# Re-division of the PSUM banks between the attention scores and the shared work rotation, with the semaphore counts, tail weight turning and FFN outputs that depend on it

A Trainium2 kernel in raw Bass, reviewed for correctness before it was run.

## The reference

~~~python
import numpy as np
import jax
import jax.numpy as jnp
def _softmax(x, axis=-1):
    return jax.nn.softmax(x, axis=axis)
def _gelu(x):
    return jax.nn.gelu(x, approximate=True)
def _silu(x):
    return jax.nn.silu(x)
def _sigmoid(x):
    return jax.nn.sigmoid(x)
def _layernorm(x, axis=-1, eps=1e-05):
    m = jnp.mean(x, axis=axis, keepdims=True)
    v = jnp.var(x, axis=axis, keepdims=True)
    return (x - m) / jnp.sqrt(v + eps)
def _scatter_add(tgt, idx, src, axis=0):
    return tgt.at[idx].add(src)
def _segment_sum(src, seg, n):
    return jax.ops.segment_sum(src, seg, n)
kernel_name = 'mk_seq_postln_d1_jaxref_r8_70a0e4'
def setup_inputs(seed: int=0):
    np.random.seed(seed)
    _w = jnp.asarray
    def _L0_attn_setup():
        import jax, jax.numpy as jnp
        import numpy as np
        B, S, D_MODEL = (2, 256, 128)
        NUM_HEADS, ATTN_DIM = (16, 64)
        key = jax.random.key(seed)
        ks = jax.random.split(key, 9)
        scale = 1.0 / np.sqrt(D_MODEL)
        states = jax.random.normal(ks[0], (B, S, D_MODEL), dtype=jnp.float32)
        Wq = jax.random.normal(ks[1], (D_MODEL, NUM_HEADS * ATTN_DIM), dtype=jnp.float32) * scale
        bq = jnp.zeros((NUM_HEADS * ATTN_DIM,), dtype=jnp.float32)
        Wk = jax.random.normal(ks[2], (D_MODEL, NUM_HEADS * ATTN_DIM), dtype=jnp.float32) * scale
        bk = jnp.zeros((NUM_HEADS * ATTN_DIM,), dtype=jnp.float32)
        Wv = jax.random.normal(ks[3], (D_MODEL, NUM_HEADS * ATTN_DIM), dtype=jnp.float32) * scale
        bv = jnp.zeros((NUM_HEADS * ATTN_DIM,), dtype=jnp.float32)
        Wo = jax.random.normal(ks[4], (NUM_HEADS * ATTN_DIM, D_MODEL), dtype=jnp.float32) * scale
        bo = jnp.zeros((D_MODEL,), dtype=jnp.float32)
        return {'states': states, 'Wq': Wq, 'bq': bq, 'Wk': Wk, 'bk': bk, 'Wv': Wv, 'bv': bv, 'Wo': Wo, 'bo': bo}
    _L0_attn_in = _L0_attn_setup()
    def _L0_ffn_setup():
        import jax, jax.numpy as jnp
        import numpy as np
        E, D, F = (8, 128, 512)
        B, S = (4, 256)
        def _layernorm(x, g, b, eps=1e-05):
            mu = jnp.mean(x, axis=-1, keepdims=True)
            var = jnp.var(x, axis=-1, keepdims=True)
            return (x - mu) * jax.lax.rsqrt(var + eps) * g + b
        key = jax.random.key(seed)
        ks = jax.random.split(key, 5)
        return {'input_features': jax.random.normal(ks[0], (B, S, D), jnp.float32), 'centroids': jax.random.normal(ks[1], (E, D), jnp.float32) * 0.1, 'ln_g': jnp.ones((E, D), jnp.float32), 'ln_b': jnp.zeros((E, D), jnp.float32), 'w1': jax.random.normal(ks[2], (E, F, D), jnp.float32) * (1.0 / np.sqrt(D).astype(np.float32)), 'b1': jnp.zeros((E, F), jnp.float32), 'w2': jax.random.normal(ks[3], (E, D, F), jnp.float32) * (1.0 / np.sqrt(F).astype(np.float32)), 'b2': jnp.zeros((E, D), jnp.float32)}
    _L0_ffn_in = _L0_ffn_setup()
    _d = {'L0_attn_states': _L0_attn_in['states'], 'L0_attn_Wq': _L0_attn_in['Wq'], 'L0_attn_bq': _L0_attn_in['bq'], 'L0_attn_Wk': _L0_attn_in['Wk'], 'L0_attn_bk': _L0_attn_in['bk'], 'L0_attn_Wv': _L0_attn_in['Wv'], 'L0_attn_bv': _L0_attn_in['bv'], 'L0_attn_Wo': _L0_attn_in['Wo'], 'L0_attn_bo': _L0_attn_in['bo'], 'L0_ffn_centroids': _L0_ffn_in['centroids'], 'L0_ffn_ln_g': _L0_ffn_in['ln_g'], 'L0_ffn_ln_b': _L0_ffn_in['ln_b'], 'L0_ffn_w1': _L0_ffn_in['w1'], 'L0_ffn_b1': _L0_ffn_in['b1'], 'L0_ffn_w2': _L0_ffn_in['w2'], 'L0_ffn_b2': _L0_ffn_in['b2']}
    _x0 = _d['L0_attn_states']
    _d['L0_attn_states'] = jax.random.normal(jax.random.fold_in(jax.random.key(seed), 1), (8, 256, 128), dtype=_x0.dtype)
    del _x0
    return _d
def reference(L0_attn_states, L0_attn_Wq, L0_attn_bq, L0_attn_Wk, L0_attn_bk, L0_attn_Wv, L0_attn_bv, L0_attn_Wo, L0_attn_bo, L0_ffn_centroids, L0_ffn_ln_g, L0_ffn_ln_b, L0_ffn_w1, L0_ffn_b1, L0_ffn_w2, L0_ffn_b2):
    def _L0_attn_ref(states, Wq, bq, Wk, bk, Wv, bv, Wo, bo):
        import jax, jax.numpy as jnp
        import numpy as np
        B, S, D_MODEL = (2, 256, 128)
        NUM_HEADS, ATTN_DIM = (16, 64)
        b, s, _ = states.shape
        h, d = (NUM_HEADS, ATTN_DIM)
        def proj(W, bias):
            y = jnp.tanh(states @ W + bias)
            return y.reshape(b, s, h, d).transpose(0, 2, 1, 3)
        q, k, v = (proj(Wq, bq), proj(Wk, bk), proj(Wv, bv))
        alpha = jnp.einsum('bhqd,bhkd->bhqk', q, k) / jnp.sqrt(jnp.float32(d))
        causal = jnp.tril(jnp.ones((s, s), dtype=bool))
        alpha = jnp.where(causal, alpha, jnp.finfo(jnp.float32).min)
        alpha = jax.nn.softmax(alpha, axis=-1)
        ctx = jnp.einsum('bhqk,bhkd->bhqd', alpha, v)
        ctx = ctx.transpose(0, 2, 1, 3).reshape(b, s, h * d)
        return jnp.tanh(ctx @ Wo + bo)
    def _L0_ffn_ref(input_features, centroids, ln_g, ln_b, w1, b1, w2, b2):
        import jax, jax.numpy as jnp
        import numpy as np
        E, D, F = (8, 128, 512)
        B, S = (4, 256)
        def _layernorm(x, g, b, eps=1e-05):
            mu = jnp.mean(x, axis=-1, keepdims=True)
            var = jnp.var(x, axis=-1, keepdims=True)
            return (x - mu) * jax.lax.rsqrt(var + eps) * g + b
        Bf, Sf, Df = input_features.shape
        x = input_features.reshape(-1, Df)
        aff = x @ centroids.T
        assign = jnp.argmax(aff, axis=1)
        order = jnp.argsort(assign)
        xs = x[order]
        es = assign[order]
        alpha = jax.nn.sigmoid(jnp.take_along_axis(aff[order], es[:, None], axis=1))
        nE = centroids.shape[0]
        y = jnp.zeros_like(xs)
        for e in range(nE):
            h = _layernorm(xs, ln_g[e], ln_b[e])
            h = jax.nn.relu(h @ w1[e].T + b1[e])
            ye = xs + h @ w2[e].T + b2[e]
            y = y + jnp.where((es == e)[:, None], ye, 0.0)
        out_sorted = alpha * y + (1.0 - alpha) * xs
        inv = jnp.argsort(order)
        return out_sorted[inv].reshape(Bf, Sf, Df)
    x = L0_attn_states
    x = _layernorm(x + _L0_attn_ref(x, L0_attn_Wq, L0_attn_bq, L0_attn_Wk, L0_attn_bk, L0_attn_Wv, L0_attn_bv, L0_attn_Wo, L0_attn_bo), axis=-1)
    x = _layernorm(x + _L0_ffn_ref(x, L0_ffn_centroids, L0_ffn_ln_g, L0_ffn_ln_b, L0_ffn_w1, L0_ffn_b1, L0_ffn_w2, L0_ffn_b2), axis=-1)
    return x
_drawn_inputs = setup_inputs
def setup_inputs(seed=0):
    import zlib
    import numpy as np
    out = dict(_drawn_inputs(seed))
    spreads = {'L0_attn_bq': (0.0, 0.335),
     'L0_attn_bk': (0.0, 0.464),
     'L0_attn_bv': (0.0, 0.1),
     'L0_attn_bo': (0.0, 0.1),
     'L0_ffn_ln_g': (1.0, 0.2),
     'L0_ffn_ln_b': (0.0, 0.274),
     'L0_ffn_b1': (0.0, 0.282),
     'L0_ffn_b2': (0.0, 0.1)}
    factors = {}
    for name, (base, spread) in spreads.items():
        noise = np.random.default_rng([zlib.crc32(name.encode()), seed]).standard_normal(out[name].shape)
        drawn = base * np.exp(spread * noise) if base else spread * noise
        out[name] = jnp.asarray(drawn.astype(out[name].dtype))
    for name, factor in factors.items():
        out[name] = (out[name] * factor).astype(out[name].dtype)
    return out
~~~

## The kernel before

This version passed the check below.

Parts that the change does not touch are left out, as marked.

~~~python
import math
from contextlib import ExitStack
import concourse.bass as bass
from concourse import mybir
from concourse.alu_op_type import AluOpType as ALU
ACT = mybir.ActivationFunctionType
AX = mybir.AxisListType
F32 = mybir.dt.float32
F32R = mybir.dt.float32r
BF16 = mybir.dt.bfloat16
F16 = mybir.dt.float16
I32 = mybir.dt.int32
U32 = mybir.dt.uint32
P = 128
EPS = 1e-5
BLOCK_TILES = 4
BLOCK = BLOCK_TILES * P
PAD_TILES = 8
ROW = P + 4
ALPHA, TOKEN, MEAN, RSTD = P, P + 1, P + 2, P + 3
LOADS = 8
RING = 4
PROB_FACTOR = 16.0
VALUE_FACTOR = 4096.0
def work_plan(first):
    plan = []
    for i in range(8):
        if i == 0:
            plan.append(("xT", 0))
        plan += [("q", i), ("k", i)]
        if i == 3 and not first:
            plan.append(("proj", 0))
        if i >= 3 or not first:
            plan.append(("ctxT", i))
        if i == 1:
            plan += [("v", u) for u in range(4)]
        if 2 <= i <= 5:
            plan.append(("v", i + 2))
        if not first:
            plan += {4: [("attn", 0)], 5: [("x1T", 0)], 6: [("aff", 0)], 7: [("rank", 0)]}.get(i, [])
    return plan
TAIL_PLAN = [("ctxT", 0), ("ctxT", 1), ("ctxT", 2), ("proj", 0), ("attn", 0), ("x1T", 0), ("aff", 0),
             ("rank", 0), ("count", 0)]
def attention_moe(nc, x, Wq, bq, Wk, bk, Wv, bv, Wo, bo, cen, ln_g, ln_b, w1, b1, w2, b2, out):
    B, S, D = x.shape
    HD = Wq.shape[1]
    E, F, _ = w1.shape
    N = B * S
    DH = 64
    C = HD // P
    BLOCKS = N // BLOCK
    FK = F // P
    TILES = N // P + E
    DV = DH + 1
    WBC = F + FK + 2
    SLOTS = E * N + PAD_TILES * P
    assert (S, D, DH * 2, C, BLOCK) == (2 * P, P, P, 8, 2 * S) and TILES % LOADS == 0
    slots = nc.dram_tensor("slots", [SLOTS, ROW], F32, kind="Internal").ap()
    x_rows = x.rearrange("b s d -> (b s) d")
    out_rows = out.rearrange("b s d -> (b s) d")
    with ExitStack() as ctx:
        def sb(name, shape, dt=F32):
            return ctx.enter_context(nc.sbuf_tensor(name, shape, dt))
        def sem(name):
            return ctx.enter_context(nc.semaphore(name))
        ps_scores = ctx.enter_context(nc.psum_tensor("ps_scores", [P, 4, 512], F32))
        ps_ctx = ctx.enter_context(nc.psum_tensor("ps_ctx", [P, 2, 512], F32))
        ps_work = ctx.enter_context(nc.psum_tensor("ps_work", [P, 2, 512], F32))
        ident = sb("ident", [P, P])
        seen_keys = sb("seen_keys", [P, P])
        before = sb("before", [P, P], BF16)
        ones = sb("ones", [P, P], BF16)
        ones_rows = sb("ones_rows", [64, P], F32R)
        region = sb("region", [P, E])
        expert_ids = sb("expert_ids", [P, E])
        thresholds = sb("thresholds", [P, 16])
        upto = sb("upto", [P, E, E])
        tile_ids = sb("tile_ids", [P, TILES])
        fill = sb("fill", [P, ROW])
        small_rows = sb("small_rows", [P, P])
# ... lines 81 to 84 left out
        x_res = sb("x_res", [P, BLOCK_TILES, D])
        xT_hi = sb("xT_hi", [P, BLOCK], F32R)
        xT_lo = sb("xT_lo", [P, BLOCK], F32R)
        w_hi = [sb(f"w_hi{n}", [P, HD], F32R) for n in range(4)]
        w_lo = [sb(f"w_lo{n}", [P, HD], F32R) for n in range(4)]
# ... lines 90 to 162 left out
        memset_done = sem("memset_done")
        x_loaded = sem("x_loaded")
        xres_loaded = sem("xres_loaded")
        wproj_loaded = [sem(f"wproj_loaded{n}") for n in range(4)]
        small_loaded = sem("small_loaded")
        wffn_loaded = sem("wffn_loaded")
        small_turned = sem("small_turned")
        small_ready = sem("small_ready")
        slots_filled = sem("slots_filled")
        wproj_split = sem("wproj_split")
        pool_step = sem("pool_step")
        dve_step = sem("dve_step")
        work_filled = [sem(f"work_filled{b}") for b in range(2)]
        work_drained = [sem(f"work_drained{b}") for b in range(2)]
        scores_ready = sem("scores_ready")
        exp_done = sem("exp_done")
        probs_masked = sem("probs_masked")
        p_hi_ready = sem("p_hi_ready")
        probs_ready = sem("probs_ready")
        v_split = sem("v_split")
        ctx_ready = sem("ctx_ready")
        ctx_normed = sem("ctx_normed")
        y_ready = sem("y_ready")
        var_ready = sem("var_ready")
        rstd_ready = sem("rstd_ready")
        mvout_ready = sem("mvout_ready")
        sdout_ready = sem("sdout_ready")
        x1_ready = sem("x1_ready")
# ... lines 191 to 197 left out
        turned = sem("turned")
        turn_drained = sem("turn_drained")
        table_ready = sem("table_ready")
        slots_loaded = [sem(f"slots_loaded{n}") for n in range(LOADS)]
# ... lines 202 to 204 left out
        rs3_ready = sem("rs3_ready")
        nrm_ready = sem("nrm_ready")
        twice_ready = sem("twice_ready")
        nT_filled = sem("nT_filled")
        hin_ready = sem("hin_ready")
        h_filled = sem("h_filled")
        hT_ready = sem("hT_ready")
        f_filled = sem("f_filled")
        f_drained = sem("f_drained")
        fin_ready = sem("fin_ready")
        stored = [sem(f"stored{n}") for n in range(LOADS)]
        first_plan, steady_plan = work_plan(True), work_plan(False)
        assert len(first_plan) % 2 == 0 and len(steady_plan) % 2 == 0
        def work(s, kind, i=0):
            if isinstance(s, str):
                plan, base = TAIL_PLAN, (len(first_plan) + (BLOCKS - 1) * len(steady_plan)) // 2
            elif isinstance(s, int) and s == 0:
                plan, base = first_plan, 0
            else:
                plan, base = steady_plan, (s - 1) * (len(steady_plan) // 2) + len(first_plan) // 2
            k = plan.index((kind, i))
            return k % 2, base + (k // 2 + 1)
        def wait(eng, s, value):
            if isinstance(value, int) and value <= 0:
                return
            eng.wait_ge(s, value)
        BQ, BK, BO, B1, LG, LB, CEN = 0, C, 2 * C, 2 * C + 1, 2 * C + 1 + E * FK, 2 * C + 1 + E * FK + E, 2 * C + 1 + E * FK + 2 * E
        SMALL = CEN + E
        N_SMALL = 7
        block = ctx.enter_context(nc.Block())
        @block.sync
        def _(sp):
            def x_tiles(s):
                return x_rows[bass.ds(s * BLOCK, BLOCK), :].rearrange("(t p) d -> p t d", p=P)
            sp.dma_start(x_in[:], x_tiles(0)).then_inc(x_loaded, 16)
            for n, w in enumerate((Wq, Wk, Wv)):
                sp.dma_start(stage[:, n * HD:(n + 1) * HD], w).then_inc(wproj_loaded[n], 16)
            sp.dma_start(stage[:, 3 * HD:4 * HD].rearrange("p (c d) -> p c d", c=C),
                         Wo.rearrange("(c p) d -> p c d", p=P)).then_inc(wproj_loaded[3], 16)
            sp.wait_ge(exp_done, 2)
            sp.dma_start(w1n[:].rearrange("p (e k) d -> p e k d", e=E),
                         w1.rearrange("e (k p) d -> p e k d", p=P)).then_inc(wffn_loaded, 16)
# ... lines 247 to 256 left out
            def body(s):
                b, n = work(s - 1, "xT")
                sp.wait_ge(work_drained[b], n)
                sp.dma_start(x_in[:], x_tiles(s)).then_inc(x_loaded, 16)
                wait(sp, y_ready, s - 1)
# ... lines 262 to 268 left out
            sp.wait_ge(scattered, 16 * BLOCKS * BLOCK_TILES)
            sp.wait_ge(turn_drained, 2 * E)
            for j in range(TILES):
                row = sp.value_load(table[0:1, 1, j:j + 1], min_val=0, max_val=SLOTS - P)
# ... lines 273 to 280 left out
        def _(pool):
            count = [0]
            def link(ins):
                count[0] += 1
                ins.then_inc(pool_step, 1)
                pool.wait_ge(pool_step, count[0])
            pool.memset(small_rows[:], 0.0).then_inc(memset_done, 1)
            link(pool.memset(fill[:], 0.0))
# ... lines 289 to 314 left out
            pool.nop().then_inc(consts_ready, 1)
            def mask(g, par):
                for part, (start, end, step) in enumerate(((0, 2 * BLOCK, S), (2 * BLOCK, 3 * BLOCK, P))):
                    pool.wait_ge(exp_done, 2 * g + part + 1)
                    v = probs[:, par, start:end].rearrange("p (n q) -> p n q", q=step)[:, :, 0:P]
                    pool.tensor_tensor(v, v, seen_keys[:].unsqueeze(1).broadcast_to([P, 4, P]),
# ... lines 321 to 358 left out
        def _(act):
            def tanh_qk(s, i):
                par = i % 2
                for kind, dst, base in (("q", qT, BQ), ("k", kT, BK)):
                    b, n = work(s, kind, i)
                    act.wait_ge(work_filled[b], n)
                    act.activation(dst[:, par, :], ps_work[:, b, :], ACT.Tanh,
                                   bias=small[:, base + i:base + i + 1]).then_inc(work_drained[b], 1)
            def tanh_v(s, u):
                b, n = work(s, "v", u)
                act.wait_ge(work_filled[b], n)
                wait(act, v_split, 8 * s + u - 1)
                act.activation(v32[:, u % 2, :], ps_work[:, b, :], ACT.Tanh).then_inc(work_drained[b], 1)
            def high_probs(g, par):
                for part, cols in enumerate((slice(0, 2 * BLOCK), slice(2 * BLOCK, 3 * BLOCK))):
                    act.wait_ge(probs_masked, 2 * g + part + 1)
                    act.copy(p_hi[:, par, cols], probs[:, par, cols]).then_inc(p_hi_ready, 1)
            def exp_scores(g, par):
                act.wait_ge(scores_ready, g + 1)
                ps = ps_scores[:].rearrange("p (h z) c -> p h z c", h=2)
                act.activation(probs[:, par, 0:2 * BLOCK].rearrange("p (h c) -> p h c", h=2), ps[:, :, 0, :],
                               ACT.Exp, scale=DH ** -0.5, bias=log_factor[:]).then_inc(exp_done, 1)
                act.activation(probs[:, par, 2 * BLOCK:3 * BLOCK].rearrange("p (h c) -> p h c", h=2),
                               ps[:, :, 1, 0:S], ACT.Exp, scale=DH ** -0.5, bias=log_factor[:]).then_inc(exp_done, 1)
            def tanh_out(s):
                b, n = work(s, "proj")
                act.wait_ge(work_filled[b], n)
                act.activation(aT[:], ps_work[:, b, :], ACT.Tanh, bias=small[:, BO:BO + 1]).then_inc(work_drained[b], 1)
            def copy_x1T(s):
                b, n = work(s, "x1T")
                act.wait_ge(work_filled[b], n)
                act.copy(x1T[:], ps_work[:, b, :]).then_inc(work_drained[b], 1)
            def exp_gate(blk):
                act.wait_ge(top_ready, blk + 1)
                act.activation(exp_neg[:], top[:, :, 0:1], ACT.Exp, scale=-1.0).then_inc(expneg_ready, 1)
            def body(s, first=False):
                for i in range(8):
                    if i or not first:
                        exp_scores(8 * s - 1 + i, (i + 1) % 2)
                    tanh_qk(s, i)
                    if i == 3 and not first:
                        tanh_out(s)
                    if i or not first:
                        high_probs(8 * s - 1 + i, (i + 1) % 2)
                    if i == 1:
# ... lines 404 to 411 left out
            act.wait_ge(memset_done, 1)
            for row, n, src in ((BQ, C, bq.rearrange("(c p) -> c p", p=P)), (BK, C, bk.rearrange("(c p) -> c p", p=P)),
                                (BO, 1, bo.rearrange("(c p) -> c p", p=P)), (B1, E * FK, b1.rearrange("e (k p) -> (e k) p", p=P)),
                                (LG, E, ln_g), (LB, E, ln_b), (CEN, E, cen)):
                act.dma_start(small_rows[row:row + n, :], src).then_inc(small_loaded, 16)
            act.dma_start(bv_row, bv.rearrange("(o n) -> o n", o=1)).then_inc(small_loaded, 16)
            act.wait_ge(small_turned, 1)
            act.copy(small[:, 0:SMALL], ps_ctx[:, 0, 0:SMALL]).then_inc(small_ready, 1)
            act.wait_ge(small_ready, 1)
            body(0, True)
            with act.Fori(1, BLOCKS) as s:
                body(s)
            exp_scores(8 * BLOCKS - 1, 1)
            high_probs(8 * BLOCKS - 1, 1)
            wbv = wb[:].rearrange("p (e c) -> p e c", e=E)
            def drain_turned(n):
                act.wait_ge(turned, n + 1)
                dst = wbv[:, n, 0:F] if n < E else w2T[:, (n - E) * F:(n - E + 1) * F]
                act.copy(dst, ps_scores[:, n % 4, :]).then_inc(turn_drained, 1)
            for n in range(8):
                drain_turned(n)
            tanh_out("tail")
            for n in range(8, 12):
                drain_turned(n)
            copy_x1T("tail")
            for n in range(12, 16):
                drain_turned(n)
            exp_gate(BLOCKS - 1)
            def relu(j):
                act.wait_ge(h_filled, j + 1)
                for k in range(FK):
                    act.activation(hT[:, j % 2, k * P:(k + 1) * P], ps_scores[:, j % 2, k * P:(k + 1) * P], ACT.Relu,
                                   bias=wst[:, j % RING, F + k:F + k + 1]).then_inc(hT_ready, 1)
            def twice(j):
                act.wait_ge(slots_loaded[j % LOADS], 16 * (j // LOADS + 1))
                act.mul(xx[:, j % RING, :], xg[:, j % LOADS, 0:D], 2.0).then_inc(twice_ready, 1)
            def deviation(j):
                act.wait_ge(mvout_ready, j + 1)
                act.activation(sd3[:, j % 2, :], mv3[:, j % 2, 1:2], ACT.Sqrt, bias=eps[:]).then_inc(sdout_ready, 1)
            for j in range(TILES + 3):
                if j < TILES:
# ... lines 453 to 457 left out
        def _(dve):
            count = [0]
            def link(ins):
                count[0] = count[0] + 1
                ins.then_inc(dve_step, 1)
                dve.wait_ge(dve_step, count[0])
            dve.wait_ge(consts_ready, 2)
            dve.wait_ge(small_loaded, 16 * (N_SMALL + 1))
            link(dve.tensor_copy(bv_parts[0:1, :], bv_row))
            dve.tensor_tensor(bv_parts[32:33, :], bv_row, bv_parts[0:1, :], ALU.subtract).then_inc(wproj_split, 1)
            for n in range(3):
                dve.wait_ge(wproj_loaded[n], 16)
                src = stage[:, n * HD:(n + 1) * HD]
                link(dve.tensor_copy(w_hi[n][:], src))
                dve.tensor_tensor(w_lo[n][:], src, w_hi[n][:], ALU.subtract).then_inc(wproj_split, 1)
            def split_xT(s):
                b, n = work(s, "xT")
                dve.wait_ge(work_filled[b], n)
                link(dve.tensor_copy(xT_hi[:], ps_work[:, b, :]))
                dve.tensor_tensor(xT_lo[:], ps_work[:, b, :], xT_hi[:], ALU.subtract).then_inc(work_drained[b], 1)
            def normalise(g, par):
                dve.wait_ge(ctx_ready, g + 1)
                c = ps_ctx[:, :, 0:BLOCK_TILES * DV].rearrange("p h (t e) -> p h t e", e=DV)
                link(dve.reciprocal(rden[:], c[:, :, :, DH:DV]))
                dve.tensor_tensor(ctxn[:, par].rearrange("p t h d -> p h t d"), c[:, :, :, 0:DH],
                                  rden[:].broadcast_to([P, 2, BLOCK_TILES, DH]), ALU.mult).then_inc(ctx_normed, 1)
            def low_probs(g, par):
                for part, cols in enumerate((slice(0, 2 * BLOCK), slice(2 * BLOCK, 3 * BLOCK))):
                    dve.wait_ge(p_hi_ready, 2 * g + part + 1)
                    dve.tensor_tensor(p_lo[:, par, cols], probs[:, par, cols], p_hi[:, par, cols],
                                      ALU.subtract).then_inc(probs_ready, 1)
            def split_v(s, u):
                b, n = work(s, "v", u)
                t, heads = u % 4, slice(u // 4 * C, (u // 4 + 1) * C)
                dve.wait_ge(work_drained[b], n)
                src, hi = v32[:, u % 2, :].rearrange("p (h d) -> p h d", d=DH), v_hi[:, t, heads, 0:DH]
                link(dve.tensor_scalar(hi, src, VALUE_FACTOR, None, ALU.mult))
                dve.scalar_tensor_tensor(out=v_lo[:, t, heads, :], in0=src, scalar=VALUE_FACTOR, in1=hi,
                                         op0=ALU.mult, op1=ALU.subtract).then_inc(v_split, 1)
            def split_cT(s, i, c):
                b, n = work(s, "ctxT", i)
                dve.wait_ge(work_filled[b], n)
                link(dve.tensor_copy(cT_hi[:, c, :], ps_work[:, b, :]))
                dve.tensor_tensor(cT_lo[:, c, :], ps_work[:, b, :], cT_hi[:, c, :], ALU.subtract).then_inc(work_drained[b], 1)
            def layer_norm_1(s, blk):
                b, n = work(s, "attn")
                dve.wait_ge(work_filled[b], n)
                dve.wait_ge(xres_loaded, 16 * (blk + 1))
                dve.tensor_tensor(y[:].rearrange("p t d -> p (t d)"), ps_work[:, b, :],
                                  x_res[:].rearrange("p t d -> p (t d)"), ALU.add).then_inc(work_drained[b], 1)
                dve.wait_ge(work_drained[b], n)
                for t in range(BLOCK_TILES):
                    last = dve.bn_stats(stats[:, t, :], y[:, t, :])
# ... lines 511 to 518 left out
                for t in range(BLOCK_TILES):
                    last = dve.tensor_scalar(pay[:, t, 0:D], y[:, t, :], mv[:, t, 0:1], rstd[:, t, :],
                                             ALU.subtract, ALU.mult)
                last.then_inc(x1_ready, 1)
            def inner_stats(blk):
                dve.wait_ge(x1_ready, blk + 1)
# ... lines 525 to 532 left out
            def choose(s, blk):
                b, n = work(s, "aff")
                dve.wait_ge(work_filled[b], n)
                dve.tensor_copy(aff[:].rearrange("p t e -> p (t e)"),
                                ps_work[:, b, 0:BLOCK_TILES * E]).then_inc(work_drained[b], 1)
                dve.wait_ge(work_drained[b], n)
                for t in range(BLOCK_TILES):
                    last = dve.max(top[:, t, :], aff[:, t, :])
                last.then_inc(top_ready, 1)
                dve.wait_ge(top_ready, blk + 1)
                for t in range(BLOCK_TILES):
                    last = dve.max_index(top_at[:, t, :], top[:, t, :], aff[:, t, :])
                link(last)
                link(dve.tensor_copy(top_f[:], top_at[:, :, 0:1]))
                dve.tensor_copy(seen[:, 0, :], seen[:, BLOCK_TILES, :])
                link(dve.tensor_tensor(chosen[:], expert_ids[:].unsqueeze(1).broadcast_to([P, BLOCK_TILES, E]),
                                       top_f[:].broadcast_to([P, BLOCK_TILES, E]), ALU.is_equal))
                for t in range(BLOCK_TILES):
                    link(dve.tensor_tensor(seen[:, t + 1, :], seen[:, t, :], chosen[:, t, :], ALU.add))
                dve.sem_inc(chosen_ready, 1)
            def place(s, blk):
                b, n = work(s, "rank")
                dve.wait_ge(rstd_ready, 2 * blk + 2)
                dve.wait_ge(expneg_ready, blk + 1)
                link(dve.tensor_scalar(exp_one[:], exp_neg[:], 1.0, None, ALU.add))
                dve.reciprocal(pay[:, :, ALPHA:ALPHA + 1], exp_one[:])
                dve.tensor_copy(pay[:].bitcast(I32)[:, :, TOKEN:TOKEN + 1], token_f[:])
                dve.wait_ge(work_filled[b], n)
                dve.tensor_tensor(slot8[:], ps_work[:, b, 0:BLOCK_TILES * E].rearrange("p (t e) -> p t e", e=E),
                                  region[:].unsqueeze(1).broadcast_to([P, BLOCK_TILES, E]),
                                  ALU.add).then_inc(work_drained[b], 1)
                dve.wait_ge(work_drained[b], n)
                link(dve.tensor_tensor(slot8c[:], slot8[:], chosen[:], ALU.mult))
                link(dve.tensor_reduce(slot_f[:], slot8c[:], AX.X, ALU.add))
                dve.tensor_scalar(token_f[:], token_f[:], float(BLOCK), None, ALU.add)
                dve.tensor_copy(slot_i[:].unsqueeze(2), slot_f[:]).then_inc(slot_ready, 1)
            def body(s, first=False):
                for i in range(8):
                    if i == 0:
                        split_xT(s)
                    if i == 2 and first:
                        dve.wait_ge(wproj_loaded[3], 16)
                        src = stage[:, 3 * HD:4 * HD]
                        link(dve.tensor_copy(w_hi[3][:], src))
                        dve.tensor_tensor(w_lo[3][:], src, w_hi[3][:], ALU.subtract).then_inc(wproj_split, 1)
                        dve.wait_ge(small_ready, 1)
                        dve.tensor_copy(cenT[:], small[:, CEN:CEN + E])
# ... lines 580 to 617 left out
            b, n = work("tail", "count")
            dve.wait_ge(work_filled[b], n)
            link(dve.tensor_copy(n_e[:], ps_work[:, b, 0:E]))
            link(dve.tensor_tensor(over[:], n_e[:].unsqueeze(2).broadcast_to([P, E, 16]),
# ... lines 622 to 638 left out
                dve.wait_ge(slots_loaded[q], 16 * (j // LOADS + 1))
                dve.tensor_scalar(nrm[:, j % 2, :], xg[:, q, 0:D], xg[:, q, MEAN:MEAN + 1], xg[:, q, RSTD:RSTD + 1],
                                  ALU.subtract, ALU.mult).then_inc(nrm_ready, 1)
            def scale_in(j):
                p, w = j % 2, wst[:, j % RING, :]
                dve.wait_ge(nT_filled, j + 1)
                dve.wait_ge(wst_loaded[j % RING], 16 * (j // RING + 1))
                dve.tensor_scalar(hin[:, p, :], ps_work[:, p, 0:P], w[:, F + FK:F + FK + 1],
                                  w[:, F + FK + 1:F + FK + 2], ALU.mult, ALU.add).then_inc(hin_ready, 1)
            def add_b2(j):
                e = dve.value_load(table[0:1, 0, j:j + 1], min_val=0, max_val=E - 1)
                dve.wait_ge(f_filled, j + 1)
                dve.tensor_tensor(fy[:, j % 2, :], ps_scores[:, 2 + j % 2, 0:D],
                                  b2_all[:].rearrange("p e d -> p (e d)")[:, bass.ds(e * D, D)],
                                  ALU.add).then_inc(f_drained, 1)
            def residual(j):
                dve.wait_ge(f_drained, j + 1)
                dve.wait_ge(twice_ready, j + 1)
                dve.scalar_tensor_tensor(out=fz[:, j % 2, :], in0=fy[:, j % 2, :],
                                         scalar=xg[:, j % LOADS, ALPHA:ALPHA + 1], in1=xx[:, j % RING, :],
                                         op0=ALU.mult, op1=ALU.add).then_inc(fz_ready, 1)
            def stats_out(j):
                dve.wait_ge(fz_ready, j + 1)
                dve.bn_stats(st3[:, j % 2, :], fz[:, j % 2, :]).then_inc(st3_ready, 1)
            def moments_out(j):
# ... lines 664 to 681 left out
        def _(pe):
            def fill_work(s, kind, i=0):
                b, n = work(s, kind, i)
                wait(pe, work_drained[b], n - 1)
                return b
            def transposes(b, tiles):
                for t in range(BLOCK_TILES):
                    last = pe.transpose(ps_work[:, b, t * P:(t + 1) * P], tiles[t], ident[:])
                last.then_inc(work_filled[b], 1)
            def product3(o, lhs, rhs, start=True, stop=True):
                pe.matmul(o, lhs[0], rhs[0], start=start, stop=False)
                pe.matmul(o, lhs[0], rhs[1], start=False, stop=False)
                return pe.matmul(o, lhs[1], rhs[0], start=False, stop=stop)
            def turn_x(s):
                pe.wait_ge(x_loaded, 16 * (s + 1))
                b = fill_work(s, "xT")
                transposes(b, [x_in[:, t, :] for t in range(BLOCK_TILES)])
            def drained(s, kind, i=0):
                b, n = work(s, kind, i)
                pe.wait_ge(work_drained[b], n)
            def project_qk(s, i):
                if isinstance(s, int) and i == 0:
                    pe.wait_ge(small_ready, 1)
                for w, kind in enumerate(("q", "k")):
# ... lines 706 to 711 left out
                    product3(ps_work[:, b, :], (w_hi[w][:, cols], w_lo[w][:, cols]),
                             (xT_hi[:], xT_lo[:])).then_inc(work_filled[b], 1)
            def project_v(s, u):
                if isinstance(s, int) and u == 0:
                    pe.wait_ge(wproj_split, 4)
                b = fill_work(s, "v", u)
                t, half = u % 4, u // 4
                toks, cols = slice(t * P, (t + 1) * P), slice(half * 512, (half + 1) * 512)
                pe.matmul(ps_work[:, b, :], ones_rows[:], bv_parts[:, cols], start=True, stop=False)
                product3(ps_work[:, b, :], (xT_hi[:, toks], xT_lo[:, toks]), (w_hi[2][:, cols], w_lo[2][:, cols]),
                         start=False).then_inc(work_filled[b], 1)
            def scores(g, par, s, i):
                if isinstance(s, str):
                    for kind in "qk":
                        b, n = work(BLOCKS - 1, kind, 7)
                        pe.wait_ge(work_drained[b], n)
                elif i:
                    drained(s, "q", i - 1)
                    drained(s, "k", i - 1)
                else:
                    drained_before(s)
                wait(pe, exp_done, 2 * g)
                for bb in range(2):
                    o = bb * S
                    for hh in range(2):
                        rows = slice(hh * DH, (hh + 1) * DH)
                        pe.matmul(ps_scores[:, 2 * hh, o:o + S], kT[rows, par, o:o + P], qT[rows, par, o:o + S],
                                  start=True, stop=True)
                for bb in range(2):
                    o = bb * S + P
                    for hh in range(2):
                        rows = slice(hh * DH, (hh + 1) * DH)
                        last = pe.matmul(ps_scores[:, 2 * hh + 1, bb * P:(bb + 1) * P], kT[rows, par, o:o + P],
                                         qT[rows, par, o:o + P], start=True, stop=True)
                last.then_inc(scores_ready, 1)
            def drained_before(s):
                for kind in "qk":
                    k = steady_plan.index((kind, 7)) - len(steady_plan)
                    base = (s - 1) * (len(steady_plan) // 2) + len(first_plan) // 2
                    pe.wait_ge(work_drained[k % 2], base + (k // 2 + 1))
            def contexts(g, par, pair):
                pe.wait_ge(probs_ready, 2 * (g + 1))
                wait(pe, ctx_normed, g)
                for hh in range(2):
                    h = 2 * pair + hh
                    for bb in range(2):
                        first, second = hh * BLOCK + bb * S, 2 * BLOCK + hh * S + bb * P
                        for qt, kt, at in ((0, 0, first), (1, 0, first + P), (1, 1, second)):
                            cols, tok = slice(at, at + P), 2 * bb + kt
                            o = ps_ctx[:, hh, (2 * bb + qt) * DV:(2 * bb + qt + 1) * DV]
                            pe.matmul(o, p_hi[:, par, cols], v_hi[:, tok, h, :], start=(kt == 0), stop=False)
                            pe.matmul(o[:, 0:DH], p_hi[:, par, cols], v_lo[:, tok, h, :], start=False, stop=False)
                            last = pe.matmul(o, p_lo[:, par, cols], v_hi[:, tok, h, :], start=False,
                                             stop=(kt == qt))
                last.then_inc(ctx_ready, 1)
            def turn_ctx(s, i, g, par):
                pe.wait_ge(ctx_normed, g + 1)
                b = fill_work(s, "ctxT", i)
                transposes(b, [ctxn[:, par, t].rearrange("p h d -> p (h d)") for t in range(BLOCK_TILES)])
            def project_out(s):
# ... lines 772 to 776 left out
                for c in range(C):
                    cols = slice(c * P, (c + 1) * P)
                    last = product3(ps_work[:, b, :], (w_hi[3][:, cols], w_lo[3][:, cols]),
                                    (cT_hi[:, c, :], cT_lo[:, c, :]), start=(c == 0), stop=(c == C - 1))
                last.then_inc(work_filled[b], 1)
            def turn_attn(s):
                drained(s, "proj")
# ... lines 784 to 789 left out
            def affinities(s):
                drained(s, "x1T")
                b = fill_work(s, "aff")
                for t in range(BLOCK_TILES):
                    last = pe.matmul(ps_work[:, b, t * E:(t + 1) * E], x1T[:, t * P:(t + 1) * P], cenT[:],
                                     start=True, stop=True)
                last.then_inc(work_filled[b], 1)
            def ranks(s, blk):
                pe.wait_ge(chosen_ready, blk + 1)
# ... lines 799 to 801 left out
                pe.matmul(o, ones[:], seen[:, 0:BLOCK_TILES, :].rearrange("p t e -> p (t e)"), start=False,
                          stop=True).then_inc(work_filled[b], 1)
            def body(s, first=False):
                for i in range(8):
# ... lines 806 to 832 left out
                        if i == 7:
                            ranks(s, s - 1)
            pe.wait_ge(pool_step, 4)
            pe.wait_ge(small_loaded, 16 * (N_SMALL + 1))
            pe.transpose(ps_ctx[:, 0, 0:P], small_rows[:], ident[:]).then_inc(small_turned, 1)
            pe.wait_ge(consts_ready, 2)
            body(0, True)
            pe.wait_ge(wproj_split, 5)
            with pe.Fori(1, BLOCKS) as s:
                body(s)
            def turn_weights(n):
                pe.wait_ge(exp_done, 16 * BLOCKS)
                if n >= 4:
                    pe.wait_ge(turn_drained, n - 3)
                for k in range(FK):
                    src = w1n[:, n * FK + k, :] if n < E else w2n[:, n - E, k * P:(k + 1) * P]
                    last = pe.transpose(ps_scores[:, n % 4, k * P:(k + 1) * P], src, ident[:])
                last.then_inc(turned, 1)
            scores(8 * BLOCKS - 1, 1, "tail", 0)
            contexts(8 * BLOCKS - 2, 0, C - 2)
            turn_ctx("tail", 0, 8 * BLOCKS - 3, 1)
            pe.wait_ge(wffn_loaded, 48)
            contexts(8 * BLOCKS - 1, 1, C - 1)
            turn_ctx("tail", 1, 8 * BLOCKS - 2, 0)
            for n in range(0, 4):
                turn_weights(n)
            turn_ctx("tail", 2, 8 * BLOCKS - 1, 1)
            for n in range(4, 8):
                turn_weights(n)
# ... lines 862 to 870 left out
            b = fill_work("tail", "count")
            pe.matmul(ps_work[:, b, 0:E], ones[:], seen[:, BLOCK_TILES, :], start=True, stop=True).then_inc(work_filled[b], 1)
            def turn_n(j):
                pe.wait_ge(nrm_ready, j + 1)
                if j >= 2:
                    pe.wait_ge(hin_ready, j - 1)
                pe.transpose(ps_work[:, j % 2, 0:P], nrm[:, j % 2, :], ident[:]).then_inc(nT_filled, 1)
            def up(j):
                pe.wait_ge(hin_ready, j + 1)
                if j >= 2:
                    pe.wait_ge(hT_ready, FK * (j - 1))
                for k in range(FK):
                    last = pe.matmul(ps_scores[:, j % 2, k * P:(k + 1) * P], wst[:, j % RING, k * P:(k + 1) * P],
                                     hin[:, j % 2, :], start=True, stop=True)
                last.then_inc(h_filled, 1)
            def down(j):
                e = pe.value_load(table[0:1, 0, j:j + 1], min_val=0, max_val=E - 1)
                pe.wait_ge(hT_ready, FK * (j + 1))
                if j >= 2:
                    pe.wait_ge(f_drained, j - 1)
                for k in range(FK):
                    last = pe.matmul(ps_scores[:, 2 + j % 2, 0:D], hT[:, j % 2, k * P:(k + 1) * P],
                                     w2T[:, bass.ds(e * F + k * P, D)], start=(k == 0), stop=(k == FK - 1))
                last.then_inc(f_filled, 1)
            pe.wait_ge(turn_drained, 2 * E)
            pe.wait_ge(table_ready, 1)
            for j in range(-1, TILES + 1):
                if j + 1 < TILES:
                    turn_n(j + 1)
                if 0 <= j < TILES:
                    up(j)
                if j >= 1:
                    down(j - 1)
_INS = ['L0_attn_states', 'L0_attn_Wq', 'L0_attn_bq', 'L0_attn_Wk', 'L0_attn_bk', 'L0_attn_Wv', 'L0_attn_bv',
        'L0_attn_Wo', 'L0_attn_bo', 'L0_ffn_centroids', 'L0_ffn_ln_g', 'L0_ffn_ln_b', 'L0_ffn_w1', 'L0_ffn_b1',
        'L0_ffn_w2', 'L0_ffn_b2']
_OUTS = [((8, 256, 128), 'float32')]
def kernel(**inputs):
# ... lines 909 to 914 left out
    for name in _INS:
        a = _np.ascontiguousarray(inputs[name])
        arrays[f"in_{name}_dram"] = a
        args.append(nc.dram_tensor(f"in_{name}_dram", a.shape, _mybir.dt.from_np(a.dtype), kind="ExternalInput").ap())
    for i, (shape, dtype) in enumerate(_OUTS):
        dt = _mybir.dt.from_np(_np.dtype(dtype))
        args.append(nc.dram_tensor(f"out_{i}_dram", shape, dt, kind="ExternalOutput").ap())
# ... lines 922 to 926 left out
~~~

## The change

The scores of a head pair fill only three banks' worth of columns, so both heads' second-tile scores are packed into one bank and `ps_scores` shrinks from four banks to three. The freed bank goes to `ps_work`, whose rotation becomes three deep, so TensorE can run further ahead of the ScalarE and VectorE drains. Use counts per bank are now derived from the plans, with `("k", 7)` pinned to bank 0 so that a runtime block index can still name the previous block's last key. The weight turning in the tail and the FFN down-projection are moved onto the new bank layout.

~~~diff
--- before.py
+++ after.py
@@ -40,8 +40,9 @@
             plan += {4: [("attn", 0)], 5: [("x1T", 0)], 6: [("aff", 0)], 7: [("rank", 0)]}.get(i, [])
     return plan
 TAIL_PLAN = [("ctxT", 0), ("ctxT", 1), ("ctxT", 2), ("proj", 0), ("attn", 0), ("x1T", 0), ("aff", 0),
              ("rank", 0), ("count", 0)]
+WORK_BANKS = 3
 def attention_moe(nc, x, Wq, bq, Wk, bk, Wv, bv, Wo, bo, cen, ln_g, ln_b, w1, b1, w2, b2, out):
     B, S, D = x.shape
     HD = Wq.shape[1]
     E, F, _ = w1.shape
@@ -62,11 +63,12 @@
         def sb(name, shape, dt=F32):
             return ctx.enter_context(nc.sbuf_tensor(name, shape, dt))
         def sem(name):
             return ctx.enter_context(nc.semaphore(name))
-        ps_scores = ctx.enter_context(nc.psum_tensor("ps_scores", [P, 4, 512], F32))
+        ps_scores = ctx.enter_context(nc.psum_tensor("ps_scores", [P, 3, 512], F32))
         ps_ctx = ctx.enter_context(nc.psum_tensor("ps_ctx", [P, 2, 512], F32))
-        ps_work = ctx.enter_context(nc.psum_tensor("ps_work", [P, 2, 512], F32))
+        ps_work = ctx.enter_context(nc.psum_tensor("ps_work", [P, WORK_BANKS, 512], F32))
+        ps_down = [ps_scores[:, 2, 0:D], ps_work[:, 2, 0:D]]
         ident = sb("ident", [P, P])
         seen_keys = sb("seen_keys", [P, P])
         before = sb("before", [P, P], BF16)
         ones = sb("ones", [P, P], BF16)
@@ -171,11 +173,12 @@
         slots_filled = sem("slots_filled")
         wproj_split = sem("wproj_split")
         pool_step = sem("pool_step")
         dve_step = sem("dve_step")
-        work_filled = [sem(f"work_filled{b}") for b in range(2)]
-        work_drained = [sem(f"work_drained{b}") for b in range(2)]
+        work_filled = [sem(f"work_filled{b}") for b in range(WORK_BANKS)]
+        work_drained = [sem(f"work_drained{b}") for b in range(WORK_BANKS)]
         scores_ready = sem("scores_ready")
+        head_scored = sem("head_scored")
         exp_done = sem("exp_done")
         probs_masked = sem("probs_masked")
         p_hi_ready = sem("p_hi_ready")
         probs_ready = sem("probs_ready")
@@ -213,18 +216,28 @@
         f_drained = sem("f_drained")
         fin_ready = sem("fin_ready")
         stored = [sem(f"stored{n}") for n in range(LOADS)]
         first_plan, steady_plan = work_plan(True), work_plan(False)
-        assert len(first_plan) % 2 == 0 and len(steady_plan) % 2 == 0
         def work(s, kind, i=0):
-            if isinstance(s, str):
-                plan, base = TAIL_PLAN, (len(first_plan) + (BLOCKS - 1) * len(steady_plan)) // 2
-            elif isinstance(s, int) and s == 0:
-                plan, base = first_plan, 0
-            else:
-                plan, base = steady_plan, (s - 1) * (len(steady_plan) // 2) + len(first_plan) // 2
+            plan = TAIL_PLAN if isinstance(s, str) else first_plan if isinstance(s, int) and s == 0 else steady_plan
             k = plan.index((kind, i))
-            return k % 2, base + (k // 2 + 1)
+            bank = bank_of(plan, k)
+            n = sum(bank_of(plan, j) == bank for j in range(k + 1))
+            if plan is not first_plan:
+                n = n + bank_uses(first_plan, bank)
+            if plan is steady_plan:
+                n = n + (s - 1) * bank_uses(steady_plan, bank)
+            if plan is TAIL_PLAN:
+                n = n + (BLOCKS - 1) * bank_uses(steady_plan, bank)
+            return bank, n
+        def bank_of(plan, k):
+            return (k - (plan.index(("k", 7)) if plan is not TAIL_PLAN else -1)) % WORK_BANKS
+        def bank_uses(plan, bank):
+            return sum(bank_of(plan, j) == bank for j in range(len(plan)))
+        def last_keys(s):
+            for plan in (first_plan, steady_plan):
+                assert [bank_of(plan, j) for j in range(plan.index(("k", 7)), len(plan))].count(0) == 1
+            return 0, bank_uses(first_plan, 0) + (s - 1) * bank_uses(steady_plan, 0)
         def wait(eng, s, value):
             if isinstance(value, int) and value <= 0:
                 return
             eng.wait_ge(s, value)
@@ -374,13 +387,12 @@
                     act.wait_ge(probs_masked, 2 * g + part + 1)
                     act.copy(p_hi[:, par, cols], probs[:, par, cols]).then_inc(p_hi_ready, 1)
             def exp_scores(g, par):
                 act.wait_ge(scores_ready, g + 1)
-                ps = ps_scores[:].rearrange("p (h z) c -> p h z c", h=2)
-                act.activation(probs[:, par, 0:2 * BLOCK].rearrange("p (h c) -> p h c", h=2), ps[:, :, 0, :],
-                               ACT.Exp, scale=DH ** -0.5, bias=log_factor[:]).then_inc(exp_done, 1)
-                act.activation(probs[:, par, 2 * BLOCK:3 * BLOCK].rearrange("p (h c) -> p h c", h=2),
-                               ps[:, :, 1, 0:S], ACT.Exp, scale=DH ** -0.5, bias=log_factor[:]).then_inc(exp_done, 1)
+                ps = ps_scores[:].rearrange("p b c -> p (b c)")
+                for cols in (slice(0, 2 * BLOCK), slice(2 * BLOCK, 3 * BLOCK)):
+                    act.activation(probs[:, par, cols], ps[:, cols], ACT.Exp, scale=DH ** -0.5,
+                                   bias=log_factor[:]).then_inc(exp_done, 1)
             def tanh_out(s):
                 b, n = work(s, "proj")
                 act.wait_ge(work_filled[b], n)
                 act.activation(aT[:], ps_work[:, b, :], ACT.Tanh, bias=small[:, BO:BO + 1]).then_inc(work_drained[b], 1)
@@ -426,16 +438,16 @@
             wbv = wb[:].rearrange("p (e c) -> p e c", e=E)
             def drain_turned(n):
                 act.wait_ge(turned, n + 1)
                 dst = wbv[:, n, 0:F] if n < E else w2T[:, (n - E) * F:(n - E + 1) * F]
-                act.copy(dst, ps_scores[:, n % 4, :]).then_inc(turn_drained, 1)
+                act.copy(dst, ps_scores[:, n % 3, :]).then_inc(turn_drained, 1)
             for n in range(8):
                 drain_turned(n)
             tanh_out("tail")
-            for n in range(8, 12):
+            for n in range(8, 13):
                 drain_turned(n)
             copy_x1T("tail")
-            for n in range(12, 16):
+            for n in range(13, 16):
                 drain_turned(n)
             exp_gate(BLOCKS - 1)
             def relu(j):
                 act.wait_ge(h_filled, j + 1)
@@ -550,14 +562,14 @@
                 for t in range(BLOCK_TILES):
                     link(dve.tensor_tensor(seen[:, t + 1, :], seen[:, t, :], chosen[:, t, :], ALU.add))
                 dve.sem_inc(chosen_ready, 1)
             def place(s, blk):
-                b, n = work(s, "rank")
                 dve.wait_ge(rstd_ready, 2 * blk + 2)
                 dve.wait_ge(expneg_ready, blk + 1)
                 link(dve.tensor_scalar(exp_one[:], exp_neg[:], 1.0, None, ALU.add))
                 dve.reciprocal(pay[:, :, ALPHA:ALPHA + 1], exp_one[:])
                 dve.tensor_copy(pay[:].bitcast(I32)[:, :, TOKEN:TOKEN + 1], token_f[:])
+                b, n = work(s, "rank")
                 dve.wait_ge(work_filled[b], n)
                 dve.tensor_tensor(slot8[:], ps_work[:, b, 0:BLOCK_TILES * E].rearrange("p (t e) -> p t e", e=E),
                                   region[:].unsqueeze(1).broadcast_to([P, BLOCK_TILES, E]),
                                   ALU.add).then_inc(work_drained[b], 1)
@@ -647,9 +659,9 @@
                                   w[:, F + FK + 1:F + FK + 2], ALU.mult, ALU.add).then_inc(hin_ready, 1)
             def add_b2(j):
                 e = dve.value_load(table[0:1, 0, j:j + 1], min_val=0, max_val=E - 1)
                 dve.wait_ge(f_filled, j + 1)
-                dve.tensor_tensor(fy[:, j % 2, :], ps_scores[:, 2 + j % 2, 0:D],
+                dve.tensor_tensor(fy[:, j % 2, :], ps_down[j % 2],
                                   b2_all[:].rearrange("p e d -> p (e d)")[:, bass.ds(e * D, D)],
                                   ALU.add).then_inc(f_drained, 1)
             def residual(j):
                 dve.wait_ge(f_drained, j + 1)
@@ -730,26 +742,27 @@
                     drained(s, "k", i - 1)
                 else:
                     drained_before(s)
                 wait(pe, exp_done, 2 * g)
+                def second_tiles(hh):
+                    rows = slice(hh * DH, (hh + 1) * DH)
+                    for bb in range(2):
+                        o, at = bb * S + P, hh * S + bb * P
+                        last = pe.matmul(ps_scores[:, 2, at:at + P], kT[rows, par, o:o + P], qT[rows, par, o:o + P],
+                                         start=True, stop=True)
+                    return last
+                second_tiles(0).then_inc(head_scored, 1)
                 for bb in range(2):
                     o = bb * S
                     for hh in range(2):
                         rows = slice(hh * DH, (hh + 1) * DH)
-                        pe.matmul(ps_scores[:, 2 * hh, o:o + S], kT[rows, par, o:o + P], qT[rows, par, o:o + S],
+                        pe.matmul(ps_scores[:, hh, o:o + S], kT[rows, par, o:o + P], qT[rows, par, o:o + S],
                                   start=True, stop=True)
-                for bb in range(2):
-                    o = bb * S + P
-                    for hh in range(2):
-                        rows = slice(hh * DH, (hh + 1) * DH)
-                        last = pe.matmul(ps_scores[:, 2 * hh + 1, bb * P:(bb + 1) * P], kT[rows, par, o:o + P],
-                                         qT[rows, par, o:o + P], start=True, stop=True)
-                last.then_inc(scores_ready, 1)
+                pe.wait_ge(head_scored, g + 1)
+                second_tiles(1).then_inc(scores_ready, 1)
             def drained_before(s):
-                for kind in "qk":
-                    k = steady_plan.index((kind, 7)) - len(steady_plan)
-                    base = (s - 1) * (len(steady_plan) // 2) + len(first_plan) // 2
-                    pe.wait_ge(work_drained[k % 2], base + (k // 2 + 1))
+                b, n = last_keys(s)
+                pe.wait_ge(work_drained[b], n)
             def contexts(g, par, pair):
                 pe.wait_ge(probs_ready, 2 * (g + 1))
                 wait(pe, ctx_normed, g)
                 for hh in range(2):
@@ -841,13 +854,13 @@
             with pe.Fori(1, BLOCKS) as s:
                 body(s)
             def turn_weights(n):
                 pe.wait_ge(exp_done, 16 * BLOCKS)
-                if n >= 4:
-                    pe.wait_ge(turn_drained, n - 3)
+                if n >= 3:
+                    pe.wait_ge(turn_drained, n - 2)
                 for k in range(FK):
                     src = w1n[:, n * FK + k, :] if n < E else w2n[:, n - E, k * P:(k + 1) * P]
-                    last = pe.transpose(ps_scores[:, n % 4, k * P:(k + 1) * P], src, ident[:])
+                    last = pe.transpose(ps_scores[:, n % 3, k * P:(k + 1) * P], src, ident[:])
                 last.then_inc(turned, 1)
             scores(8 * BLOCKS - 1, 1, "tail", 0)
             contexts(8 * BLOCKS - 2, 0, C - 2)
             turn_ctx("tail", 0, 8 * BLOCKS - 3, 1)
@@ -888,9 +901,9 @@
                 pe.wait_ge(hT_ready, FK * (j + 1))
                 if j >= 2:
                     pe.wait_ge(f_drained, j - 1)
                 for k in range(FK):
-                    last = pe.matmul(ps_scores[:, 2 + j % 2, 0:D], hT[:, j % 2, k * P:(k + 1) * P],
+                    last = pe.matmul(ps_down[j % 2], hT[:, j % 2, k * P:(k + 1) * P],
                                      w2T[:, bass.ds(e * F + k * P, D)], start=(k == 0), stop=(k == FK - 1))
                 last.then_inc(f_filled, 1)
             pe.wait_ge(turn_drained, 2 * E)
             pe.wait_ge(table_ready, 1)
~~~

## The check

The check is the build for the chip, then a run in the instruction-level simulator with its race detector on. The run must end, and the outputs must be finite and agree with the reference within bounds. The ways it can end:

A. it passes
B. a data race: two accesses to the same memory (SBUF, PSUM or DRAM) that nothing orders, a PSUM bank conflict among them
C. a semaphore race: a wait that different increments can meet, or an increment or clear that is not ordered with a wait and can change what the wait sees
D. deadlock or hang: instructions wait on each other for ever, whether the build finds the cycle, the simulator stops, or the run times out
E. NaN or inf turns up in an output or on the way
F. wrong values: finite, but they differ from the reference by more than the check allows
G. a read of memory that was never written or still holds another tile's data, or an access out of bounds
H. the build refuses the kernel: no space, an operand or instruction that the hardware rules do not allow, or a check of the builder such as low-precision accumulation
I. the chip stops the program with an error

## The review, before the run

**Space.** PSUM goes from 4+2+2 to 3+2+3 banks, still eight and bank-aligned. Four more semaphores remove nothing and should fit easily.

**Score layout.** The first tiles write banks 0 and 1 at `hh, o:o+S`. The second tiles write bank 2 at `hh*S + bb*P`, that is 0, 128, 256 and 384. The flattened `ps[:, cols]` therefore maps column for column onto `probs`, and `contexts` reads `2*BLOCK + hh*S + bb*P`. All 1536 columns are written before the Exp reads them. Every score matmul is a single `start=True, stop=True`, so clearing the bits of neighbouring columns loses no sum.

**Two row tiles in one bank.** Heads 0 and 1 contract over partitions 0-63 and 64-127 and now share bank 2. The Trainium skill's PSUM page says such TensorE writes into one bank and quadrant collide. `second_tiles(0).then_inc(head_scored, 1)` and `pe.wait_ge(head_scored, g + 1)` separate them. There is one increment per call, with g running 0..31 once each, so the count is exact. The next group is held by `wait(pe, exp_done, 2 * g)`.

**Rotation counts.** The first plan has 30 entries with k7 at 28, giving 10 uses per bank. The steady plan has 38 entries with k7 at 35, giving 12, 13 and 13 uses. Fill n of a bank waits for drain n-1, so drains by ScalarE and VectorE stay serialised and no wait can be met by the wrong increment.

**Boundaries.**
- First to steady: ctxT7 and xT both fall in bank 1, so xT of block 1 waits for the drain of ctxT7. The old steady-to-steady boundary had the same dependence, and VectorE reaches `split_xT` only at the start of the next body.
- Steady to steady and steady to tail: distance 2 for xT or ctxT0, as before.
- Inside a plan the distance grows from 2 to 3, which only relaxes waits.

**Buffers the old throttle might have protected.**
- `qT`/`kT`, `cT`, `xT`, `aT` and `x1T` are overwritten only after a `work_filled` that TensorE posts behind their last reader.
- `v32` has its own `v_split` wait.
- `probs` and `p_hi` are held because `contexts(g-2)` precedes `scores(g)` on TensorE.

**`drained_before`.** It now waits only for k7: bank 0, count `10 + (s-1)*12`. The asserts confirm that k7 is the last bank-0 use in both plans. q7 is covered because ScalarE runs q before k and completes in order. The code already relies on this with `last.then_inc` on VectorE. For s ≥ 2 the rank fill has also waited for q7 in bank 2.

**`sp` body.** `work(s - 1, "xT")` is right for block 1 only with a Python integer s, since bank 2 of the first plan differs from bank 1 of the steady plan. The old formula would also have given a useless negative count there with a runtime s, so that call must be static.

**Tail turning (least trusted).** `turn_weights(n)` needs n-2 drains.
- Turns 0..7 need at most 5, and ScalarE drains 0..7 before `tanh_out`.
- Turn 15 needs 13, which is why `range(8, 13)` now precedes `copy_x1T`.
- Turn 11 needs 9, but only 8 drains precede `tanh_out`. `project_out` must therefore precede turns 8..11 in the lines left out. The separate `range(4, 8)` loop just before and the plan order make that the natural reading. The opposite order would deadlock.

**FFN.** `ps_down` uses score bank 2 and work bank 2. The last work uses are count (bank 0), aff (bank 1) and rank (bank 2), all drained by VectorE before the `nrm_ready` and `hin_ready` that TensorE waits on. Score banks are covered by `turn_drained` ≥ 16. Reuse is held by `f_drained, j - 1`.

**Build.** The counts now use integer-plus-expression sums and differ per bank, which adds a little register pressure. Moving `work(s, "rank")` in `place` changes no order.

Chances: A 82%, B 4%, C 2%, D 6%, E 0.5%, F 1.5%, G 1%, H 2.5%, I 0.5%.

Forecast: A

## The result

The version passed the check.

## An earlier try

An earlier version of this change deadlocked:

~~~text
DeadlockException: Deadlock detected!
simulate(): machine quiescent with 37 timeline(s) still parked — deadlock:
  core 0 I-104: parked on SemWait { wait: SyncWait { sync_type: semaphore, id: 146, ant_name: Some("table_ready"), wait_mode: sem_ge_imm, wait_value: Some(1), wait_reg: None }, receive_overhead_ns: 0 }
  core 0 I-1074: parked on SemWait { wait: SyncWait { sync_type: semaphore, id: 141, ant_name: Some("slot_ready"), wait_mode: sem_ge_imm, wait_value: Some(4), wait_reg: None }, receive_overhead_ns: 8 }
  core 0 I-1585: parked on SemWait { wait: SyncWait { sync_type: semaphore, id: 116, ant_name: Some("work_filled0"), wait_mode: sem_ge_imm, wait_value: Some(48), wait_reg: None }, receive_overhead_ns: 8 }
  core 0 I-1587: parked on DeviceAcquire { device: Engine { engine: Activation, component: WAIT_STAGE }, role: OTHER, parts: DeviceParts { mask: 65535, mode: 0 } }
  core 0 I-1589: parked on DeviceAcquire { device: Engine { engine: Activation, component: WAIT_STAGE }, role: OTHER, parts: DeviceParts { mask: 65535, mode: 0 } }
[cut]
~~~

From that version to this one:

~~~diff
--- before.py
+++ after.py
@@ -437,22 +437,22 @@
             high_probs(8 * BLOCKS - 1, 1)
             wbv = wb[:].rearrange("p (e c) -> p e c", e=E)
             def drain_turned(n):
                 act.wait_ge(turned, n + 1)
                 dst = wbv[:, n, 0:F] if n < E else w2T[:, (n - E) * F:(n - E + 1) * F]
                 act.copy(dst, ps_scores[:, n % 3, :]).then_inc(turn_drained, 1)
             for n in range(8):
                 drain_turned(n)
             tanh_out("tail")
-            for n in range(8, 12):
+            for n in range(8, 13):
                 drain_turned(n)
             copy_x1T("tail")
-            for n in range(12, 16):
+            for n in range(13, 16):
                 drain_turned(n)
             exp_gate(BLOCKS - 1)
             def relu(j):
                 act.wait_ge(h_filled, j + 1)
                 for k in range(FK):
                     act.activation(hT[:, j % 2, k * P:(k + 1) * P], ps_scores[:, j % 2, k * P:(k + 1) * P], ACT.Relu,
                                    bias=wst[:, j % RING, F + k:F + k + 1]).then_inc(hT_ready, 1)
             def twice(j):
                 act.wait_ge(slots_loaded[j % LOADS], 16 * (j // LOADS + 1))
~~~

## Which parts matter

Each of these was run through the same check:

- the change without its part at lines 378 to 437 (from `ps = ps_scores[:].rearrange("p (h z) c -> p h z c", h=2)`) of the kernel before: was refused by the build ("ValueError: Cannot solve for z in group ["h", "z"]. input_dims = [["p"], ["h", "z"], ["c"]], input_shape = [128, 3, 512], assignments = {"h": 2} /   line 371, in attention_moe: @block.scalar /   line 434, in _: body(0, True)")
- the change without its part at lines 738 to 892 (from `pe.matmul(ps_scores[:, 2 * hh, o:o + S], kT[rows, par, o:o + P], qT[ro`) of the kernel before: was refused by the build ("IndexError: index 3 for dimension 1 is out of range [0, 3) for [128, 3, 512]. Note bass does not support negative indexing. /   line 693, in attention_moe: @block.tensor /   line 859, in _: body(0, True)")

## Why

**Tail turning: decided by the earlier try.** In code order, ScalarE runs drains 0 to 7, `tanh_out("tail")`, a further run of drains, and then `copy_x1T("tail")`. The last drains follow. TensorE runs `turn_weights(15)` ahead of the x1T fill. The lines holding that fill are left out, but the deadlock requires this order, because the wait of turn 15 is the only one that a 13th drain meets.

With three banks, `pe.wait_ge(turn_drained, n - 2)` makes turn 15 wait for 13 drains. The earlier try ran `range(8, 12)` before `copy_x1T`, so only 12 drains came first. The 13th drain stood behind `copy_x1T`, `copy_x1T` waited for the x1T fill, and that fill stood behind turn 15.

The tool line `work_filled0` with `wait_value: Some(48)` is that ScalarE wait. Bank 0 has 10 uses in the first plan, 3 × 12 in the steady trips, 47 for tail `ctxT` 2 and 48 for `x1T`. TensorE's own parked wait is not in the visible part of the message.

With four banks, turn 15 needed `n - 3` = 12, so 12 drains just sufficed. The move to `range(8, 13)` and `range(13, 16)` is the whole difference between the deadlock and the pass. Turn 11 now needs 9 drains while only 8 precede `tanh_out`. The pass therefore implies that the proj fill comes before turn 11.

**Rotation counts.** The first plan has 30 entries and 10 uses per bank. The steady plan has 38, with 12, 13 and 13. Each fill waits for the previous drain of its own bank (`wait(pe, work_drained[b], n - 1)`), so unequal counts do no harm.

`("k", 7)` is at index 28 in one plan and 35 in the other. A plain `k % 3` would give banks 1 and 2, and a runtime block index could not name one bank for both. Pinning it to bank 0 gives `10 + (s - 1) * 12`. The assert needs `("k", 7)` to be the last use of bank 0. The steady plan ends with banks 0, 1, 2, so one more entry at its end would trip it.

**Shared bank 2 of the scores.** The two heads use different row tiles, and both write `ps_scores[:, 2, ...]`. `second_tiles(0).then_inc(head_scored, 1)` and `pe.wait_ge(head_scored, g + 1)` order the two, with one increment per group. The next group waits on `wait(pe, exp_done, 2 * g)`. The version without this wait was not run.

**Column layout.** `at = hh * S + bb * P` puts the second tiles in the order that `contexts` reads as `2 * BLOCK + hh * S + bb * P`. The flat read `ps[:, cols]` then matches `probs`. Swapping `hh` and `bb` would mix heads and batches and give finite wrong values (not run).

**FFN banks.** `ps_down` takes score bank 2 and work bank 2, while `turn_n` uses only work banks 0 and 1, and `up` score banks 0 and 1. Tail `rank` is the last earlier use of work bank 2. `place` drains it on VectorE before the `hin_ready` that leads to `down`. `f_drained` at `j - 1` guards reuse.

**What is not settled.** The two left-out runs stop at build, on `input_shape = [128, 3, 512]` and on `index 3 for dimension 1`. They show only that the old addressing cannot live with three score banks, not that any one wait is needed. `drained_before` now waits for the last key alone. The pass shows no race there, but the order of `project_qk` and `scores` is left out. Nothing shown measures whether the third work bank saves time.

## On a chip

The Trainium skill's PSUM page says that writes from different row tiles into one bank and quadrant collide unless software separates them, and that an increment attached to the matmul fires at its completion; by the code, `head_scored` gives that separation. The check counts a PSUM bank conflict as a data race, but nothing shown says whether that covers two TensorE writes from different row tiles, so the pass may not test the wait on this point. Speed on a chip is also not shown.

## The review in hindsight

The forecast was right, and the deciding step was the count in the tail: "Turn 15 needs 13, which is why `range(8, 13)` now precedes `copy_x1T`." The earlier try failed at exactly that place with one drain fewer. The review also picked the tail turning as the least trusted area.

It handled turn 11 fairly. It gave the need (9 drains) against the supply (8 before `tanh_out`), and said that the proj fill must then come first in lines left out. The pass bears this out.

The counts of 10 and 12 for bank 0 agree with the 48 in the deadlock message, which does not touch the counts of the other banks.

There is one real slip, without effect on the result. The review speaks of "Four more semaphores", but the change adds three: one in `work_filled`, one in `work_drained`, and `head_scored`.

## What to carry to other kernels

When a ring of banks is made shorter, recompute every wait of the form "n minus depth", then list how many drains the other engine issues before each of its own blocking waits. Here going from four banks to three raised the last need from 12 to 13, and a drain loop that had just sufficed became a deadlock across two engines. When outputs of different row tiles of one tiling mode are packed into one PSUM bank and quadrant, order them, for instance with a semaphore on the last matmul of the earlier row tile and a wait for it before the first matmul of the later one, since the PSUM page says the hardware does not arbitrate.
